# A change to a kernel

A Trainium2 kernel in raw Bass. Each change is traced through the code before it is run; then its result is given, and at the end why.

## The inputs

From the reference program:

~~~python
kernel_name = 'mk_lm_tower_d1_tok_ids1024_r4_ac8eb6'
~~~

The reference program's inputs, by name, type and shape:

~~~text
x: int32 [2, 2048]
L0_tok_emb: float32 [8000, 256]
L0_tok_wq: float32 [256, 256]
L0_tok_bq: float32 [256]
L0_tok_wk: float32 [256, 256]
L0_tok_bk: float32 [256]
L0_tok_wv: float32 [256, 256]
L0_tok_bv: float32 [256]
L0_tok_wo: float32 [256, 256]
L0_tok_bo: float32 [256]
L0_attn_f_in_w: float32 [1024, 256]
L0_attn_f_conv_w: float32 [512, 4]
L0_attn_f_conv_b: float32 [512]
L0_attn_f_xproj_w: float32 [48, 512]
L0_attn_f_dt_w: float32 [512, 16]
L0_attn_f_dt_b: float32 [512]
L0_attn_f_A_log: float32 [512, 16]
L0_attn_f_D: float32 [512]
L0_attn_f_out_w: float32 [256, 512]
L0_attn_b_in_w: float32 [1024, 256]
L0_attn_b_conv_w: float32 [512, 4]
L0_attn_b_conv_b: float32 [512]
L0_attn_b_xproj_w: float32 [48, 512]
L0_attn_b_dt_w: float32 [512, 16]
L0_attn_b_dt_b: float32 [512]
L0_attn_b_A_log: float32 [512, 16]
L0_attn_b_D: float32 [512]
L0_attn_b_out_w: float32 [256, 512]
L0_ffn_U1: float32 [256, 64]
L0_ffn_V1: float32 [64, 1024]
L0_ffn_b1: float32 [1024]
L0_ffn_U2: float32 [1024, 64]
L0_ffn_V2: float32 [64, 256]
L0_ffn_b2: float32 [256]
~~~

## The kernel

This version passes the check below. Parts that the changes do not touch are left out, as marked.

~~~python
import concourse.bass as bass
from concourse import mybir
from contextlib import ExitStack, contextmanager
import numpy as np
FP32 = mybir.dt.float32
F32R = mybir.dt.float32r
I32 = mybir.dt.int32
U32 = mybir.dt.uint32
ALU = mybir.AluOpType
ACT = mybir.ActivationFunctionType
AX = mybir.AxisListType
P = 128
B, S, D = 2, 2048, 256
T = B * S
VOCAB = 8000
H, DK = 16, 16
HG = 4
G = B * H // HG
HP = HG // 2
PARTS = 2
# ... lines 21 to 24 left out
CH = 512
NC = S // CH
NT = S // P
KD = D // P
VW = 32
LN_EPS = 1e-5
# ... lines 31 to 37 stand in the diff
def semaphores(nc):
    taken = []
    def sem(name, start=ONE):
        taken.append(nc.alloc_semaphore(name=name))
        if start:
            nc.sync.sem_inc(taken[-1], start)
        return taken[-1]
    yield sem
    nc.clear_and_free_semaphores(taken)
# ... lines 47 to 52 left out
def embed_and_project(nc, sem, x, emb, weights, biases, q_scr, k_scr, v_all):
    with ExitStack() as ctx:
        def sb(name, shape, dt):
            return ctx.enter_context(nc.sbuf_tensor(name, shape, dt))
        def pb(name, shape, dt):
            return ctx.enter_context(nc.psum_tensor(name, shape, dt))
        ident = sb("p_ident", [P, P], FP32)
        w_sb = [sb(f"p_w{n}", [P, KD, D], FP32) for n in "qkv"]
        b_col = [sb(f"p_b{n}", [P, KD], FP32) for n in "qk"]
        bv_row = sb("p_bv", [P, D], FP32)
# ... lines 63 to 67 left out
        rows = sb("p_rows", [P, 2, 4, D], FP32)
        hT = sb("p_hT", [P, 2, KD, CH], FP32)
        parts = [sb(f"p_parts{n}", [P, 2, PARTS, KD, CH], F32R) for n in "qk"]
        ps_t = pb("p_ps_t", [P, KD, CH], FP32)
        ps_qk = [pb(f"p_ps_{n}", [P, KD, CH], FP32) for n in "qk"]
        ps_v = pb("p_ps_v", [P, 4, D], FP32)
        ids_in = sem("ids_in")
        w_in = sem("w_in")
# ... lines 76 to 91 left out
        with nc.Block() as block:
            @block.sync
            def _(sp):
                sp.dma_start(ids_i[:, :], x.rearrange("b (n p) -> (b n) p", p=P)).then_inc(ids_in, 16)
                for w, src in zip(w_sb, weights):
                    sp.dma_start(w[:, :, :], src.rearrange("(k p) n -> p k n", p=P)).then_inc(w_in, 16)
                for bc, src in zip(b_col, biases):
                    sp.dma_start(bc[:, :], src.rearrange("(k p) -> p k", p=P),
                                 allow_slow_non_contiguous=True).then_inc(w_in, 16)
                sp.dma_start(bv_row[:, :], biases[2].partition_broadcast(P)).then_inc(w_in, 16)
                for b, c, n, buf in chunks(sp):
                    for a, scr in enumerate((q_scr, k_scr)):
                        sp.wait_ge(parts_ok[a], ONE + n + 1)
                        for i in range(PARTS):
                            dst = scr[i, bass.ds(b, 1), :, bass.ds(c * CH, CH)].rearrange("b (k p) s -> p (b k) s", p=P)
                            sp.dma_start(dst, parts[a][:, buf, i].bitcast(FP32)).then_inc(stored[a][buf], 16)
# ... lines 108 to 124 left out
            def _(pe):
                pe.wait_ge(ident_ok, ONE + 1)
                pe.wait_ge(ids_step, ONE + 4)
                nc.tensor.transpose(ps_t[:, 0, 0:NI], ids_f[:, 3], ident[0:NI, 0:NI]).then_inc(ids_col, 1)
                pe.sem_inc(rows_free, 2)
                pe.wait_ge(ids_ok, ONE + 1)
                pe.wait_ge(w_in, ONE + 96)
# ... lines 132 to 157 left out
            def _(act):
                act.wait_ge(w_in, ONE + 96)
                for b, c, n, buf in chunks(act):
                    act.wait_ge(ht_ps, ONE + n + 1)
                    nc.scalar.activation(hT[:, buf], ps_t[:, :, :], ACT.Copy).then_inc(ht_ok, 1)
                    for a in range(2):
                        act.wait_ge(mm_done[a], ONE + n + 1)
                        act.wait_ge(stored[a][buf], ONE + (n - buf) * 8 * PARTS)
                        for m in range(KD):
                            nc.scalar.activation(parts[a][:, buf, 0, m], ps_qk[a][:, m], ACT.Identity,
                                                 bias=b_col[a][:, m:m + 1]).then_inc(high_ok[a], 1)
            @block.vector
            def _(dve):
# ... lines 171 to 173 left out
                nc.vector.tensor_scalar(ids_f[:, 1], ids_f[:, 0], 0.0, float(VOCAB), ALU.is_lt, ALU.mult).then_inc(ids_step, 1)
                dve.wait_ge(ids_step, ONE + 2)
                nc.vector.tensor_tensor(ids_f[:, 2], ids_f[:, 0], ids_f[:, 1], ALU.add).then_inc(ids_step, 1)
# ... lines 177 to 180 left out
                dve.wait_ge(w_in, ONE + 96)
                for b, c, n, buf in chunks(dve):
# ... lines 183 to 190 left out
                    for g in range(H // HG):
                        cols = slice(g * HG * DK, (g + 1) * HG * DK)
# ... lines 193 to 197 left out
def attention(nc, sem, q_scr, k_scr, v_all, o_scr):
    with ExitStack() as ctx:
        def sb(name, shape, dt):
            return ctx.enter_context(nc.sbuf_tensor(name, shape, dt))
# ... lines 202 to 221 left out
        ones_first, ones_ok = sem("ones_first"), sem("ones_ok")
# ... lines 223 to 240 left out
        def slot(i):
# ... lines 242 to 259 left out
        with nc.Block() as block:
            @block.sync
            def _(sp):
                def load(g, buf, heads=range(HG), parts=range(len(Q_PART))):
                    for h in heads:
                        first, pair = h % 2 * (P // 2), h // 2
                        for stack, scr, part in ((k_st, k_scr, K_PART), (q_st, q_scr, Q_PART)):
                            src = scr.rearrange("a b (g h d) s -> a (b g) h d s", h=HG, d=DK)
                            for i in parts:
                                rows = src[part[i], bass.ds(g, 1), h].rearrange("g d s -> (g d) s")
                                dst = stack[first + i * DK:first + (i + 1) * DK, buf].bitcast(FP32)
                                if stack is k_st:
                                    sp.dma_start(dst[:, pair], rows).then_inc(loaded[buf][h], 16)
# ... lines 273 to 290 left out
                sp.wait_ge(ones_ok, ONE + 2)
# ... lines 292 to 311 left out
            def _(pool):
# ... lines 313 to 318 left out
                for i, first in enumerate((P // 4, 3 * P // 4)):
                    nc.gpsimd.memset(k_st[first:first + P // 4, 1].bitcast(FP32), 1.0).then_inc(ones_ok, 1)
                    pool.wait_ge(ones_ok, ONE + i + 1)
# ... lines 322 to 342 left out
            def _(pe):
# ... lines 344 to 347 left out
                def max_score(buf, c, i):
                    pair, st, tc, half = i // 32, i // 8 % 4, i // 2 % 4, i % 2
# ... lines 350 to 375 left out
                def values(buf, t, half):
                    cols = slice(half * CH // 2, (half + 1) * CH // 2)
# ... lines 378 to 429 left out
            def _(act):
                def copy_neg(m):
# ... lines 432 to 434 left out
                    nc.scalar.activation(neg_rows[:, 0], ps_n, ACT.Copy).then_inc(neg_h, 1)
                def copy_out(e):
                    act.wait_ge(pv_done, ONE + NT * e)
                    act.wait_ge(o_stored, ONE + 16 * HG * (e - 1))
                    nc.scalar.activation(o_sb[:, :], ps_o[:, :], ACT.Copy).then_inc(o_copied, 1)
                def chunk(g, c, first, with_neg):
                    e = g * NC + c
                    for t in range(NT):
                        if t >= PR or not first:
                            act.wait_ge(pv_done, ONE + e * NT + t - PR + 1)
                        for j in range(HG):
# ... lines 446 to 449 left out
                            nc.scalar.activation(probs[:, t % PR, HEADS[j]], turned(i), ACT.Exp, scale=float(DK) ** -0.5).then_inc(exped, 1)
                            if t == LAG - 1 and j == HG - 1 and not first:
                                copy_out(e)
                copy_neg(0)
                def body(g, buf, first, last):
                    chunk(g, 0, first, True)
# ... lines 456 to 462 left out
            def _(dve):
# ... lines 464 to 475 left out
                for first in (P // 4, 3 * P // 4):
                    nc.vector.memset(k_st[first:first + P // 4, 0].bitcast(FP32), 1.0).then_inc(ones_first, 1)
                with dve.Fori(0, G * NC) as m:
                    maxima(m)
def normalize(nc, dve, h, stats, mv, std, rstd, xn, sems, n):
    step, mv_ok, std_ok, xn_ok = sems
    for t in range(4):
        last = nc.vector.bn_stats(stats[:, t], h[:, t])
# ... lines 484 to 487 left out
        last = nc.vector.bn_aggr(mv[:, t], stats[:, t])
# ... lines 489 to 492 left out
    for t in range(4):
        last = nc.vector.tensor_scalar(xn[:, t], h[:, t], mv[:, t, 0:1], rstd[:, t:t + 1], ALU.subtract, ALU.mult)
# ... lines 495 to 498 left out
            for buf in range(2):
                yield b, j * 2 + buf, b * NC + j * 2 + buf, buf
NX = 2
NA = 2
# ... lines 503 to 512 stand in the diff
            return (held or ctx).enter_context(nc.sbuf_tensor("m_" + name, shape, dt))
        def ob(name, shape, dt):
            return ctx_out.enter_context(nc.sbuf_tensor("o_" + name, shape, dt))
        def pb(name, shape, dt):
            return ctx.enter_context(nc.psum_tensor("m_" + name, shape, dt))
        def s_(name):
            return sem("m_" + name, 0)
        STEPS = 2 * B * NC
        LAST = STEPS * TILES
        def where(s):
            z, b, p = s // (B * NC), s // NC % B, s % NC
            return z, b, p, (NC - 1 - p if z else p)
        ident = sb("ident", [P, P], FP32)
        win = sb("win", [P, KD, 2 * DI], FP32)
# ... lines 527 to 538 stand in the diff
        proj = sb("proj", [XPW, 2, CH], FP32)
        bt = sb("bt", [P, 2, NTB, DS], FP32)
        delta = sb("delta", [P, 2, ND, CH], FP32)
        du = sb("du", [P, ND, CH], FP32)
        dut = sb("dut", [P, 2, NTB, DI], FP32)
        carry = sb("carry", [P, DS, ND], FP32)
        ps_y = pb("ps_y", [P, ND, CH], FP32)
        ps_x = pb("ps_x", [P, NX, CH], FP32)
        ps_a = pb("ps_a", [P, NA, CH], FP32)
        o_w = ob("w", [P, KD, D], FP32)
        o_bias = ob("bias", [P, D], FP32)
# ... lines 550 to 555 left out
        h = ob("h", [P, 2, 4, D], FP32)
        h_xn = ob("xn", [P, 2, 4, D], FP32)
# ... lines 558 to 560 left out
        std, rstd = ob("std", [P, 4], FP32), ob("rstd", [P, 4], FP32)
        ps_h = ps_y.rearrange("p (a t) (k d) -> p a (t k) d", a=2, d=D)
        ps_t, ps_i = ps_x, ps_a
        cleared, ident_ok = sem("m_cleared"), sem("m_ident_ok")
        w_in, win_x, win_z, xn_in = s_("w_in"), s_("win_x"), s_("win_z"), [s_("xn_in0"), s_("xn_in1")]
# ... lines 566 to 572 stand in the diff
        stored = s_("stored")
        ow_in, eps_ok = sem("o_w_in"), sem("o_eps_ok")
        in_ok = [sem("o_in0"), sem("o_in1")]
        sums_in, pick_ok, spread_ok, inv_ps = sem("o_sums_in"), sem("o_pick_ok"), sem("o_spread_ok"), sem("o_inv_ps")
        inv_ok, on_ok, h_ps, hh_ok = sem("o_inv_ok"), sem("o_on_ok"), sem("o_h_ps"), sem("o_h_ok")
# ... lines 578 to 604 stand in the diff
        order = sorted(((u, j) for u in range(STEPS + 2) for j in PE_AT if exists(u, j)),
                       key=lambda x: (x[0] * TILES + PE_AT[x[1]][0], x[1]))
        by_act = [(u, j) for u, j in order if not (CONV <= j < YT or DELTA <= j < Z)]
# ... lines 608 to 623 stand in the diff
                eng.wait_ge(conved, u * ND + j - CONV + 1)
            elif DELTA <= j < Z:
                eng.wait_ge(delta_ok, u * ND + j - DELTA + 1)
            else:
                eng.wait_ge(taken, takes[u, j])
        def load_xn(s):
            z, b, p, c = where(s)
            if s >= 2:
                nc.sync.wait_ge(filled, number[s - 2, Z + NTB - 1] + 1)
            nc.sync.dma_start(xn[:, s % 2], xn_scr[b, :, c * CH:(c + 1) * CH].rearrange("(k p) s -> p k s", p=P)
                         ).then_inc(xn_in[s % 2], 16)
        def load_win_x(z):
            if z:
                nc.sync.wait_ge(filled, number[STEPS // 2 - 1, XH + ND - 1] + 1)
            nc.sync.dma_start(win[:, :, 0:DI], win_t[z][:, 0:DI].rearrange("(k p) m -> p k m", p=P)).then_inc(win_x, 16)
        def load_win_z(z):
            if z:
                nc.sync.wait_ge(filled, number[STEPS // 2 - 1, Z + NTB - 1] + 1)
            nc.sync.dma_start(win[:, :, DI:2 * DI], win_t[z][:, DI:2 * DI].rearrange("(k p) m -> p k m", p=P)).then_inc(win_z, 16)
        def store_c(s):
            nc.sync.wait_ge(taken, takes[s, PROJ])
            nc.sync.dma_start(c_scr[s % 2], proj[X_C:X_C + DS, s % 2]).then_inc(c_out, 16)
        def make_du(s, dts):
            nc.gpsimd.wait_ge(delta_ok, s * ND + dts[-1] + 1)
            nc.gpsimd.wait_ge(x_ok, s + 1)
            if s:
                nc.gpsimd.wait_ge(filled, number[s - 1, DUT + NTB - 1] + 1)
            for dt in dts:
                last = nc.gpsimd.tensor_tensor(du[:, dt], delta[:, s % 2, dt], xc[:, s % 2, dt], ALU.mult)
            last.then_inc(du_ok, 1)
        def fill(s, j, part):
            z, b, p, c = where(s if s < STEPS else 0)
            q, f = s % 2, number[s, j]
            bank = ps_a[:, f % NA]
# ... lines 658 to 673 stand in the diff
                for tb in range(NTB):
                    last = nc.tensor.transpose(bank[:, tb * P:(tb + 1) * P], zs[:, q, tb, dt * P:(dt + 1) * P], ident[:, :])
            elif j < YT:
                dt = j - CONV
# ... lines 678 to 690 stand in the diff
                    last = nc.tensor.transpose(bank[:, tb * DS:(tb + 1) * DS], proj[X_B:X_B + DS, q, tb * P:(tb + 1) * P],
# ... lines 692 to 698 stand in the diff
                if tb == 0:
                    nc.tensor.wait_ge(du_ok, (s + 1) * len(DU_AT))
                for dt in range(ND):
                    last = nc.tensor.transpose(bank[:, dt * P:(dt + 1) * P], du[:, dt, tb * P:(tb + 1) * P], ident[:, :])
            if final:
                last.then_inc(filled, 1)
        def take(s, j):
            z, b, p, c = where(s if s < STEPS else 0)
            q, f = s % 2, number[s, j]
            bank = ps_a[:, f % NA]
            if j == XH:
                if s:
                    nc.scalar.wait_ge(filled, number[s - 1, CONV + ND - 1] + 1)
                    nc.scalar.wait_ge(conved, s * ND)
                    nc.scalar.wait_ge(taken, takes[s - 1, XH + ND - 1])
                else:
                    nc.scalar.wait_ge(zero_ok, 1)
                kept = nothing[:, :, :] if p == 0 else xh[:, :, HB:2 * HB] if z else xh[:, :, CH:CH + HB]
                nc.scalar.activation(xh[:, :, HB + CH:] if z else xh[:, :, 0:HB], kept, ACT.Copy).then_inc(halo_ok, 1)
                nc.scalar.wait_ge(halo_ok, s + 1)
            nc.scalar.wait_ge(filled, f + 1)
            if j < CONV:
                nc.scalar.activation(xh[:, j, HB:HB + CH], bank, ACT.Copy).then_inc(taken, 1)
            elif j < PROJ:
                if j == YT and s > 2:
                    nc.scalar.wait_ge(stored, 16 * (s - 2))
                nc.scalar.activation(ysb[:, j - YT], bank, ACT.Copy).then_inc(taken, 1)
# ... lines 726 to 732 stand in the diff
                nc.scalar.activation(zs[:, q, j - Z], bank, ACT.Copy).then_inc(taken, 1)
            else:
                nc.scalar.activation(dut[:, q, j - DUT], bank, ACT.Copy).then_inc(taken, 1)
        def silu_x(s):
            nc.scalar.wait_ge(conved, (s + 1) * ND)
            for dt in range(ND):
                last = nc.scalar.activation(xc[:, s % 2, dt], xc[:, s % 2, dt], ACT.Silu, bias=cols[:, where(s)[0], 0, dt:dt + 1])
            last.then_inc(x_ok, 1)
        def silu_z(s):
            nc.scalar.wait_ge(taken, takes[s, Z + NTB - 1])
# ... lines 743 to 761 stand in the diff
        def take_conv(s, j):
# ... lines 763 to 790 stand in the diff
            load_win_x(0)
# ... lines 792 to 804 stand in the diff
                    for tap in range(DC - 1):
                        last = nc.vector.tensor_scalar(taps[:, z, dt, tap], ident[:, :], conv_w[:, z, dt, tap:tap + 1], None, ALU.mult)
                last.then_inc(taps_ok, 1)
        with nc.Block() as block:
            @block.sync
            def _(sp):
# ... lines 811 to 822 left out
                for s in range(2):
                    sp.wait_ge(x_stored[s], ONE + 16)
                    load_xn(s)
            @block.gpsimd
            def _(pool):
                identity(nc.gpsimd, ident[:, :], cleared, ident_ok)
# ... lines 829 to 831 left out
            def _(pe):
                def transposes(n):
                    pe.wait_ge(xn_ok, ONE + n + 1)
                    pe.wait_ge(t_ok, ONE + n)
                    for t in range(4):
                        for k in range(KD):
                            last = nc.tensor.transpose(ps_t[:, k, t * P:(t + 1) * P], h_xn[:, n % 2, t, k * P:(k + 1) * P], ident[:, :])
                    last.then_inc(t_ps, 1)
                def spread_inverse(n):
                    b, c = n // NC, n % NC
                    rows = slice(c * B * H, (c + 1) * B * H)
                    heads = P // DK
                    for m in range(KD):
                        first = b * H + m * heads
                        last = nc.tensor.matmul(ps_i[:, m], spread[rows, first:first + heads].rearrange("p h d -> p (h d)"), sums[rows, :],
# ... lines 847 to 870 left out
            def _(act):
                rows = B * H
                for q in range(NC):
                    act.dma_start(sums[q * rows:(q + 1) * rows, :],
                                  o_scr[:, :, DK, q * CH:(q + 1) * CH].rearrange("g h s -> (g h) s")).then_inc(sums_in, 16)
                act.wait_ge(eps_ok, ONE + 1)
                def root(n):
                    act.wait_ge(mv_ok, ONE + n + 1)
                    nc.scalar.activation(std[:, :], mv[:, :, 1], ACT.Sqrt, bias=eps[:, :]).then_inc(std_ok, 1)
                def turned(n):
# ... lines 881 to 884 left out
                    nc.scalar.activation(xt[:, buf], ps_t[:, :, :], ACT.Copy).then_inc(t_ok, 1)
                    act.dma_start(h_scr[n * 4:(n + 1) * 4].rearrange("t p d -> p t d"), h[:, buf]).then_inc(h_stored[buf], 16)
                    act.wait_ge(t_ok, ONE + n + 1)
                    act.dma_start(xn_scr[b, :, c * CH:(c + 1) * CH].rearrange("(k p) s -> p k s", p=P), xt[:, buf]).then_inc(x_stored[buf], 16)
                for n in range(CHUNKS + 1):
                    if n:
# ... lines 891 to 897 stand in the diff
                for buf in range(2):
                    act.wait_ge(h_stored[buf], ONE + 16 * CHUNKS // 2)
                    act.wait_ge(x_stored[buf], ONE + 16 * CHUNKS // 2)
            @block.vector
            def _(dve):
                def scale(n):
# ... lines 904 to 907 left out
                    nc.vector.tensor_tensor(o_n[:, n % 2], o_in[:, n % 2], ps_i[:, :, :], ALU.mult).then_inc(on_ok, 1)
                def norm(n):
# ... lines 910 to 913 left out
                    nc.vector.tensor_tensor(h[:, buf], ps_h[:, buf], o_bias[:, None, :].to_broadcast([P, 4, D]), ALU.add).then_inc(hh_ok, 1)
# ... lines 915 to 919 left out
                nc.vector.reduce_max(pick[:, :], ident.rearrange("p (c n) -> p n c", n=B * H), AX.X).then_inc(pick_ok, 1)
# ... lines 921 to 924 left out
                dve.wait_ge(ow_in, ONE + 32)
                for n in range(CHUNKS + 1):
                    if n < CHUNKS:
                        scale(n)
# ... lines 929 to 935 stand in the diff
        cb = sb("cb", [P, 2, CQ, CH], FP32, ctx_steps)
        bu = sb("bu", [P, NBU, NTB, DI], FP32, ctx_steps)
        da = sb("da", [P, NDA, CH], FP32, ctx_steps)
        hs = sb("hs", [P, NHS, CH], FP32, ctx_steps)
        g = sb("g", [P, NG, CH], FP32, ctx_steps)
        with nc.Block() as block:
            @block.sync
            def _(sp):
                def load_c(s, h):
                    n = s * (DS // CQ) + h
                    if n >= 2:
                        sp.wait_ge(g_ok, (n - 1) * CQ * ND)
                    if h == 0:
                        sp.wait_ge(c_out, 16 * (s + 1))
                    sp.dma_start(cb[:, n % 2], c_scr[s % 2, h * CQ:(h + 1) * CQ].partition_broadcast(P)).then_inc(c_in[n % 2], 16)
                def store_y(s):
# ... lines 952 to 969 stand in the diff
                        load_win_z(1)
                    if s + 1 < STEPS:
                        load_c(s + 1, 0)
                store_y(STEPS - 1)
                sp.wait_ge(stored, 16 * STEPS)
            @block.gpsimd
            def _(pool):
                for dts in DU_AT.values():
                    make_du(0, dts)
                for t in range(LAST):
                    s, k = divmod(t, TILES)
                    n = k // ND
                    quarter = s * (DS // CQ) + n // CQ
                    if k % (CQ * ND) == 0:
                        pool.wait_ge(c_in[quarter % 2], 16 * (quarter // 2 + 1))
                    if t >= NG:
                        pool.wait_ge(summed, t - NG + 1)
                    pool.wait_ge(h_ok, t + 1)
                    nc.gpsimd.tensor_tensor(g[:, t % NG], hs[:, t % NHS], cb[:, quarter % 2, n % CQ], ALU.mult).then_inc(g_ok, 1)
                    i = k % ND
                    z, p = where(s)[0], where(s)[2]
# ... lines 991 to 1000 stand in the diff
            def _(pe):
                def inject(t):
# ... lines 1003 to 1009 stand in the diff
                        last = nc.tensor.transpose(ps_x[:, t % NX, tb * P:(tb + 1) * P],
                                                   bu[:, (s * DS + n) % NBU, tb, i * P:(i + 1) * P], ident[:, :])
                    last.then_inc(bu_ps, 1)
                def add(t):
                    s, k = divmod(t, TILES)
                    n, i = divmod(k, ND)
                    if n == 0 and s:
                        pe.wait_ge(y_ok, (s - 1) * ND + i + 1)
                    pe.wait_ge(g_ok, t + 1)
                    for tb in range(NTB):
                        last = nc.tensor.matmul(ps_y[:, i, tb * P:(tb + 1) * P], g[:, t % NG, tb * P:(tb + 1) * P], ident[:, :],
# ... lines 1021 to 1031 stand in the diff
                    for part in range(parts[j]):
                        if (u - 1) * TILES + PE_AT[j][part] < 0:
                            fill(u, j, part)
                for t in range(LAST + LAG):
                    if t < LAST:
                        inject(t)
# ... lines 1038 to 1044 stand in the diff
                for j in range(YT, PROJ):
# ... lines 1046 to 1052 stand in the diff
                    s, n = divmod(m, DS)
                    if n == 0:
                        act.wait_ge(taken, takes[s, DUT + tb])
                    if by_dve(m) and tb == NTB - 1:
# ... lines 1057 to 1059 left out
                    nc.scalar.activation(bu[:, m % NBU, tb], dut[:, s % 2, tb], ACT.Copy, scale=bt[:, s % 2, tb, n:n + 1]).then_inc(bt_ok, 1)
                act.wait_ge(a_ok, 1)
                for tb in range(NTB):
                    turn(0, tb)
                for t in range(LAST):
                    s, k = divmod(t, TILES)
                    n, i = divmod(k, ND)
                    z, q = where(s)[0], s % 2
                    if k == 0:
                        act.wait_ge(delta_ok, (s + 1) * ND)
                    if s * DS + n + 1 < STEPS * DS:
                        turn(s * DS + n + 1, i)
                    if t >= NDA:
                        act.wait_ge(h_ok, t - NDA + 1)
                    nc.scalar.activation(da[:, t % NDA], delta[:, q, i], ACT.Exp, scale=a_cur[:, z, i, n:n + 1]).then_inc(da_ok, 1)
                    for u, j in due(ACT_AT, t):
                        act_stage(u, j)
                for j in range(YT, PROJ):
                    take(STEPS + 1, j)
            @block.vector
            def _(dve):
                def gate(s, i):
                    dve.wait_ge(z_ok, s + 1)
                    dve.wait_ge(summed, s * TILES + (DS - 1) * ND + i + 1)
                    gated = zs[:, s % 2, :, i * P:(i + 1) * P]
                    nc.vector.tensor_tensor(gated, ps_y[:, i].rearrange("p (t d) -> p t d", d=P), gated, ALU.mult).then_inc(y_ok, 1)
                def turn(m):
                    s, n = divmod(m, DS)
                    dve.wait_ge(taken, takes[s, DUT + NTB - 1])
                    if m >= NBU:
# ... lines 1090 to 1096 stand in the diff
                    s, k = divmod(t, TILES)
                    z, b, p, c = where(s)
                    n, i = divmod(k, ND)
                    rev = slice(None, None, -1) if z else slice(None)
                    if t >= NHS:
                        dve.wait_ge(g_ok, t - NHS + 1)
                        if i == 0 and where((t - NHS) // TILES)[2] < NC - 1:
                            dve.wait_ge(carry_ok, carries(t - NHS))
                    if p and i == 0:
                        dve.wait_ge(carry_ok, carries(t - TILES))
                    dve.wait_ge(da_ok, t + 1)
# ... lines 1108 to 1118 stand in the diff
                    gate(STEPS - 1, i)
def mamba_out_and_ffn(nc, sem, y_scr, ow_t, h_scr, u1, v1, b1, u2, v2, b2, out):
    NF = FF // P
    NY = 2 * DI // P
    NCH = T // CH
    with ExitStack() as ctx:
        def sb(name, shape, dt):
            return ctx.enter_context(nc.sbuf_tensor("ffn_" + name, shape, dt))
        def pb(name, shape, dt):
            return ctx.enter_context(nc.psum_tensor("ffn_" + name, shape, dt))
        ident = sb("ident", [P, P], FP32)
        wo = sb("wo", [P, NY, D], FP32)
# ... lines 1131 to 1134 left out
        wv2 = sb("v2", [2 * RK, D], FP32)
        bias2 = sb("b2", [P, D], FP32)
        eps = sb("eps", [P, 1], FP32)
        y = sb("y", [P, 2, NY, CH], FP32)
        h = sb("h", [P, 2, 4, D], FP32)
        xn = sb("xn", [P, 2, 4, D], FP32)
# ... lines 1141 to 1144 left out
        res = sb("res", [P, 2, 4, D], FP32)
# ... lines 1146 to 1148 left out
        ps_h = pb("ps_h", [P, 4, D], FP32)
# ... lines 1150 to 1152 left out
        def s_(name, start=ONE):
            return sem("ffn_" + name, start)
        w_in, cleared, ident_ok, eps_ok = s_("w_in"), s_("cleared"), s_("ident_ok"), s_("eps_ok")
        wo_in = s_("wo_in")
        y_in = [s_("y_in0"), s_("y_in1")]
        h_ps, h_ok = s_("h_ps"), s_("h_ok")
        step, mv_ok, std_ok, xn_ok = s_("step"), s_("mv_ok"), s_("std_ok"), s_("xn_ok")
        t_ps, t_ok, p_ps, p_ok = s_("t_ps"), s_("t_ok"), s_("p_ps"), s_("p_ok")
        g_ps, g_ok, q_ps, q_ok, o_ps = s_("g_ps"), s_("g_ok"), s_("q_ps"), s_("q_ok"), s_("o_ps")
        hb_ok, res_ok = s_("hb_ok"), s_("res_ok")
        stored = [s_("stored0"), s_("stored1")]
# ... lines 1164 to 1169 left out
        with nc.Block() as block:
# ... lines 1171 to 1183 left out
            def _(pool):
                identity(nc.gpsimd, ident[:, :], cleared, ident_ok)
                nc.gpsimd.memset(eps[:, :], LN_EPS).then_inc(eps_ok, 1)
            @block.tensor
            def _(pe):
# ... lines 1189 to 1203 left out
                def body(n, buf, last_chunk):
# ... lines 1205 to 1213 left out
                    def up(pair):
                        for half in range(2):
                            m, rows = 2 * pair + half, slice(half * RK, (half + 1) * RK)
# ... lines 1217 to 1241 left out
                pe.wait_ge(w_in, ONE + 9 * 16)
# ... lines 1243 to 1246 left out
            def _(act):
                def root(n):
                    act.wait_ge(mv_ok, ONE + n + 1)
                    nc.scalar.activation(std[:, :], mv[:, :, 1], ACT.Sqrt, bias=eps[:, :]).then_inc(std_ok, 1)
                def copy_t(n):
                    act.wait_ge(t_ps, ONE + n + 1)
                    nc.scalar.activation(xt[:, :, :], ps_t, ACT.Copy).then_inc(t_ok, 1)
                def body(n, buf, last_chunk):
                    act.wait_ge(p_ps, ONE + n + 1)
                    nc.scalar.activation(pt[:, :], ps_pq[:, :], ACT.Copy).then_inc(p_ok, 1)
                    for m in range(NF):
# ... lines 1258 to 1260 left out
                        nc.scalar.activation(hid[:, buf, m], ps_g[:, m % 4], ACT.Gelu_apprx_tanh,
                                             bias=bias1[:, m:m + 1]).then_inc(g_ok, 1)
                    act.wait_ge(q_ps, ONE + n + 1)
                    nc.scalar.activation(qt[:, :], ps_pq[:, :], ACT.Copy).then_inc(q_ok, 1)
# ... lines 1265 to 1269 left out
                act.dma_start(bias2[:, :], b2.partition_broadcast(P)).then_inc(w_in, 16)
                for half in range(2):
                    act.dma_start(wu1[:, :, half * RK:(half + 1) * RK], u1.rearrange("(k p) r -> p k r", p=P)).then_inc(w_in, 16)
                act.dma_start(bias1[:, :], b1.rearrange("(k p) -> p k", p=P), allow_slow_non_contiguous=True).then_inc(w_in, 16)
                for half in range(2):
                    act.dma_start(wv1[half * RK:(half + 1) * RK, :], v1).then_inc(w_in, 16)
                act.dma_start(wu2[:, :, :], u2.rearrange("(k p) r -> p k r", p=P)).then_inc(w_in, 16)
                for half in range(2):
                    act.dma_start(wv2[half * RK:(half + 1) * RK, :], v2).then_inc(w_in, 16)
                act.wait_ge(eps_ok, ONE + 1)
                act.wait_ge(w_in, ONE + 9 * 16)
# ... lines 1281 to 1286 left out
            def _(dve):
                def norm(n, buf):
                    dve.wait_ge(h_ps, ONE + n + 1)
                    dve.wait_ge(y_in[buf], ONE + (n - buf) * 24 + 48)
                    nc.vector.tensor_tensor(h[:, buf], ps_h[:, :, :], h[:, buf], ALU.add).then_inc(h_ok, 1)
# ... lines 1292 to 1294 left out
                    nc.vector.tensor_tensor(res[:, buf], h[:, buf], bias2[:, None, :].to_broadcast([P, 4, D]),
                                            ALU.add).then_inc(hb_ok, 1)
                def finish(n, buf):
                    dve.wait_ge(hb_ok, ONE + n + 1)
                    dve.wait_ge(o_ps, ONE + n + 1)
                    nc.vector.tensor_tensor(res[:, buf], ps_h[:, :, :], res[:, buf], ALU.add).then_inc(res_ok, 1)
# ... lines 1301 to 1304 left out
                dve.wait_ge(w_in, ONE + 9 * 16)
# ... lines 1306 to 1333 left out
def laid_out(name, value):
    if name.endswith("_in_w") or name.endswith("_dt_w"):
        return value.T
    if name.endswith("_xproj_w"):
        rows = np.zeros((XPW, DI), value.dtype)
        for first, part in ((X_DT, slice(0, R)), (X_DT2, slice(0, R)), (X_B, slice(R, R + DS)), (X_C, slice(R + DS, R + 2 * DS))):
# ... lines 1340 to 1357 left out
~~~

## The check

Each version is built for the chip and then run in the instruction-level simulator with its race detector on. The run must end, and the outputs must be finite and agree with the reference within bounds. A version can fail by a data race, a semaphore race, a deadlock, NaN or inf, wrong values, a read of memory that it has not written, or a refusal by the build. The simulator fills memory that was never written with NaN and refuses most reads of bytes that still belong to an earlier tile. The race detector takes semaphore waits and drains, with what follows from them, as order. Queue order serves between TensorE's matmuls and transposes, except in the row-tile case below; on another engine it does not order a compute instruction's write after an earlier compute instruction's read, whatever the distance. It also counts as data races, when nothing orders them, two engines on one PSUM bank and 32-partition quadrant, reads included; two matmuls from different row tiles of one tiling mode into one bank and quadrant; and two Pool instructions in which different Q7 cores both read or both write the same 16 partitions, the cores being counted from each operand's start partition. A wait on an engine's compute instruction covers its earlier compute instructions. Most reads of SBUF or PSUM bytes last written under another tensor's name are refused, padding included.

## Change 1, to the kernel above

~~~diff
--- before.py
+++ after.py
@@ -31,7 +31,7 @@
 DI, DS, DC, R = 512, 16, 4, 16
 ND = DI // P
 X_DT, X_B, X_C, X_DT2 = 0, 32, 64, 96
-XPW = X_DT2 + R
+XPW = X_DT2 + R + 1
 FF, RK = 1024, 64
 ONE = 1
 @contextmanager
@@ -503,10 +503,11 @@
 TILES = ND * DS
 NTB = CH // P
 NDA, NHS, NG, NBU = 9, 8, 5, 3
+HALF = CH // 2
+LIMIT = 44.0
 HB = DC - 1
 LAG = 4
 CQ = 2
-CAP = 20.0
 def attention_out_and_mamba(nc, sem, o_scr, wo, bo, h_scr, dirs, win_t, xp_t, dtw_t, xn_scr, y_scr, c_scr):
     with ExitStack() as ctx, ExitStack() as ctx_out, ExitStack() as ctx_steps:
         def sb(name, shape, dt, held=None):
@@ -527,12 +528,13 @@
         wxp = sb("wxp", [P, 2, ND, XPW], FP32)
         wdt = sb("wdt", [XPW, 2, DI], FP32)
         conv_w = sb("conv_w", [P, 2, ND, DC], FP32)
-        cols = sb("cols", [P, 2, 3, ND], FP32)
+        cols = sb("cols", [P, 2, 2, ND], FP32)
         a_cur = sb("a_cur", [P, 2, ND, DS], FP32)
+        ones = sb("ones", [P, 1], FP32)
         taps = sb("taps", [P, 2, ND, DC - 1, P], FP32)
         xn = sb("xn", [P, 2, KD, CH], FP32)
         xh = sb("xh", [P, ND, HB + CH + HB], FP32)
-        skip = sb("skip", [P, CH], FP32)
+        skip_d = sb("skip_d", [P, ND, P], FP32)
         nothing = sb("nothing", [P, ND, HB], FP32)
         xc = sb("xc", [P, 2, ND, CH], FP32)
         zs = sb("zs", [P, 2, NTB, DI], FP32)
@@ -566,7 +568,7 @@
         taps_ok, a_exp, a_ok = s_("taps_ok"), s_("a_exp"), s_("a_ok")
         filled, taken, conved = s_("filled"), s_("taken"), s_("conved")
         z_ok, x_ok, delta_ok, du_ok = s_("z_ok"), s_("x_ok"), s_("delta_ok"), s_("du_ok")
-        capped, e_ok, ln_ok, halo_ok = s_("capped"), s_("e_ok"), s_("ln_ok"), s_("halo_ok")
+        halo_ok = s_("halo_ok")
         c_out, c_in = s_("c_out"), [s_("c_in0"), s_("c_in1")]
         bt_ok, da_ok, bu_ps, h_ok, carry_ok = s_("bt_ok"), s_("da_ok"), s_("bu_ps"), s_("h_ok"), s_("carry_ok")
         g_ok, summed, y_ok = s_("g_ok"), s_("summed"), s_("y_ok")
@@ -578,27 +580,28 @@
         step, mv_ok, std_ok, xn_ok = sem("o_step"), sem("o_mv_ok"), sem("o_std_ok"), sem("o_xn_ok")
         t_ps, t_ok = sem("o_t_ps"), sem("o_t_ok")
         h_stored, x_stored = [sem("o_hs0"), sem("o_hs1")], [sem("o_xs0"), sem("o_xs1")]
-        skip_ok, skipped = s_("skip_ok"), s_("skipped")
+        skip_made, skipped = s_("skip_made"), s_("skipped")
+        ln_ok, e_ok, ones_ok = s_("ln_ok"), s_("e_ok"), s_("ones_ok")
         bt_dve, zero_ok = s_("bt_dve"), s_("zero_ok")
         XH, CONV, YT, PROJ, BT, DELTA, Z, DUT = 0, 4, 8, 12, 13, 14, 18, 22
         FILLS = 26
-        PE_AT = {XH: (-12, -11), XH + 1: (-6, -5), XH + 2: (-4, -3), XH + 3: (-2, -1),
-                 CONV: (2, 3, 4), YT: (5,), CONV + 1: (7, 8, 9), YT + 1: (10,), CONV + 2: (11, 12, 13), YT + 2: (14,),
-                 CONV + 3: (16, 17, 18), YT + 3: (19,), Z: (21, 22), PROJ: (25, 26, 27, 28),
-                 Z + 1: (29, 30), BT: (31,), Z + 2: (33, 34),
-                 DELTA: (37,), DELTA + 1: (37,), DELTA + 2: (44,), DELTA + 3: (44,),
-                 Z + 3: (50, 51), DUT: (54,), DUT + 1: (55,), DUT + 2: (56,), DUT + 3: (57,)}
-        SILU, SOFTPLUS = FILLS, FILLS + 2
-        ACT_AT = {XH: -6, XH + 1: 0, XH + 2: 2, XH + 3: 4, YT: 13, YT + 1: 18, YT + 2: 22, YT + 3: 25, SILU: 26,
-                  Z: 28, PROJ: 33, Z + 1: 35, BT: 36, Z + 2: 39, SOFTPLUS: 44, SOFTPLUS + 1: 50,
-                  Z + 3: 56, DUT: 59, DUT + 1: 60, DUT + 2: 61, DUT + 3: 62}
+        PE_AT = {XH: (-78, -77, -76, -76), XH + 1: (-75, -74, -73, -73), XH + 2: (-72, -71, -70, -69), XH + 3: (-68, -67, -66, -65),
+                 CONV: (-31, -30, -30, -29, -28, -28), CONV + 1: (-26, -26, -25, -24, -24, -23),
+                 CONV + 2: (-23, -22, -21, -21, -20, -19), CONV + 3: (-19, -18, -17, -17, -16, -15),
+                 PROJ: (0, 0, 1, 1, 2, 2, 3, 3), YT: (5,), YT + 1: (6,), BT: (7,),
+                 DELTA: (9,), DELTA + 1: (9,), DELTA + 2: (14,), DELTA + 3: (14,), YT + 2: (18,), YT + 3: (19,),
+                 Z: (20, 20, 21, 22), Z + 1: (22, 23, 24, 24), DUT: (25,), Z + 2: (26, 26, 27, 27), DUT + 1: (28,),
+                 Z + 3: (29, 30, 31, 31), DUT + 2: (32,), DUT + 3: (37,)}
+        SILU, SOFTPLUS = FILLS, FILLS + 1
+        ACT_AT = {XH: -70, XH + 1: -67, XH + 2: -63, XH + 3: -59, PROJ: 9, YT: 11, YT + 1: 12, BT: 13,
+                  SOFTPLUS: 15, SOFTPLUS + 1: 20, YT + 2: 24, YT + 3: 25, Z: 28, Z + 1: 30, DUT: 31, Z + 2: 34, DUT + 1: 35,
+                  Z + 3: 37, DUT + 2: 38, DUT + 3: 43, SILU: 56}
         JOIN = FILLS
-        DVE_AT = {CONV: 4, CONV + 1: 9, CONV + 2: 13, CONV + 3: 18,
-                  DELTA: 37, DELTA + 1: 38, JOIN: 42, JOIN + 1: 43,
-                  DELTA + 2: 44, DELTA + 3: 45, JOIN + 2: 48, JOIN + 3: 49}
-        DU_AT = {43: (0, 1), 49: (2, 3)}
+        DVE_AT = {CONV: -27, CONV + 1: -22, CONV + 2: -18, CONV + 3: -14,
+                  JOIN: 12, JOIN + 1: 12, JOIN + 2: 17, JOIN + 3: 17}
+        DU_AT = {14: (0, 1), 19: (2, 3)}
         GATE_AT = 2
-        SKIP_AT = (2, 5, 8, 13)
+        SKIP_AT = (1, 2, 1, 2)
         parts = {j: len(PE_AT[j]) for j in PE_AT}
         def exists(u, j):
             return 2 <= u if YT <= j < PROJ else u < STEPS
@@ -608,16 +611,18 @@
         number = {x: f for f, x in enumerate(order)}
         takes = {x: f + 1 for f, x in enumerate(by_act)}
         def due(at, slot):
-            found = [(u, j) for j, k in at.items() for u in range(STEPS + 2) if (u - 1) * TILES + k == slot]
+            found = [(u, j) for j, k in at.items() for u in range(-1, STEPS + 2) if (u - 1) * TILES + k == slot]
             return sorted(found, key=lambda x: x[1])
         CHUNKS = B * NC
         def carries(t):
             s, n = t // TILES, t % TILES // ND
             return (s // NC * (NC - 1) + s % NC) * DS + n + 1
         def by_dve(m):
-            return m % 2 == 1
+            return m % 4 != 0
+        def scaled_by_dve(m):
+            return sum(by_dve(x) for x in range(m + 1))
         def scaled_by_act(m):
-            return (m + 1) * NTB - (m + 1) // 2
+            return (m + 1) * NTB - scaled_by_dve(m)
         def evacuated(eng, f):
             u, j = order[f]
             if CONV <= j < YT:
@@ -658,16 +663,19 @@
             first, final = part == 0, part == parts[j] - 1
             if f >= NA and first:
                 evacuated(nc.tensor, f - NA)
+            half, k = divmod(part, max(parts[j] // 2, 1))
+            begin, end = k == 0, k == parts[j] // 2 - 1
+            t0, t1 = half * HALF, (half + 1) * HALF
             if j < CONV:
                 if j == XH and first:
                     nc.tensor.wait_ge(xn_in[q], 16 * (s // 2 + 1))
                     nc.tensor.wait_ge(win_x, 16 * (z + 1))
-                last = nc.tensor.matmul(bank, win[:, part, j * P:(j + 1) * P], xn[:, q, part], start=first, stop=final)
+                last = nc.tensor.matmul(bank[:, t0:t1], win[:, k, j * P:(j + 1) * P], xn[:, q, k, t0:t1], start=begin, stop=end)
             elif Z <= j < DUT:
                 tb = j - Z
                 if first:
                     nc.tensor.wait_ge(win_z, 16 * (z + 1))
-                last = nc.tensor.matmul(bank, xn[:, q, part, tb * P:(tb + 1) * P], win[:, part, DI:2 * DI], start=first, stop=final)
+                last = nc.tensor.matmul(bank[:, t0:t1], xn[:, q, k, tb * P:(tb + 1) * P], win[:, k, DI + t0:DI + t1], start=begin, stop=end)
             elif YT <= j < PROJ:
                 dt = j - YT
                 nc.tensor.wait_ge(y_ok, (s - 2) * ND + dt + 1)
@@ -678,13 +686,13 @@
                 if dt == 0 and first:
                     nc.tensor.wait_ge(taps_ok, z + 1)
                     nc.tensor.wait_ge(taken, takes[s, XH + ND - 1])
-                back = part + 1
+                back = k + 1
                 start = HB + back if z else HB - back
-                last = nc.tensor.matmul(bank, taps[:, z, dt, DC - 1 - back], xh[:, dt, start:start + CH], start=first, stop=final)
+                last = nc.tensor.matmul(bank[:, t0:t1], taps[:, z, dt, DC - 1 - back], xh[:, dt, start + t0:start + t1], start=begin, stop=end)
             elif j == PROJ:
                 if first:
                     nc.tensor.wait_ge(x_ok, s + 1)
-                last = nc.tensor.matmul(bank[0:XPW], wxp[:, z, part], xc[:, q, part], start=first, stop=final)
+                last = nc.tensor.matmul(bank[0:XPW, t0:t1], wxp[:, z, k], xc[:, q, k, t0:t1], start=begin, stop=end)
             elif j == BT:
                 nc.tensor.wait_ge(taken, takes[s, PROJ])
                 for tb in range(NTB):
@@ -692,7 +700,7 @@
                                                ident[X_B:X_B + DS, X_B:X_B + DS])
             elif j < Z:
                 dt = j - DELTA
-                rows = slice(X_DT2, X_DT2 + R) if dt % 2 else slice(X_DT, X_DT + R)
+                rows = slice(X_DT2, X_DT2 + R + 1) if dt % 2 else slice(X_DT, X_DT + R + 1)
                 last = nc.tensor.matmul(bank, wdt[rows, z, dt * P:(dt + 1) * P], proj[rows, q], start=True, stop=True)
             else:
                 tb = j - DUT
@@ -726,7 +734,7 @@
             elif j == PROJ:
                 if s >= 2:
                     nc.scalar.wait_ge(c_out, 16 * (s - 1))
-                nc.scalar.activation(proj[:, q], bank[0:XPW], ACT.Copy).then_inc(taken, 1)
+                nc.scalar.activation(proj[:, q], bank[0:XPW], ACT.Identity, bias=ones[0:XPW]).then_inc(taken, 1)
             elif j == BT:
                 nc.scalar.activation(bt[:, q].rearrange("p t n -> p (t n)"), bank[:, 0:NTB * DS], ACT.Copy).then_inc(taken, 1)
             elif j < DUT:
@@ -743,19 +751,23 @@
             nc.scalar.activation(zs[:, s % 2], zs[:, s % 2], ACT.Silu).then_inc(z_ok, 1)
         def softplus(s, half):
             dts = slice(half * 2, half * 2 + 2)
-            nc.scalar.wait_ge(capped, s * ND + half * 2 + 2)
-            nc.scalar.activation(delta[:, s % 2, dts], delta[:, s % 2, dts], ACT.Exp).then_inc(e_ok, 1)
+            f = number[s, DELTA + half * 2]
+            assert f % NA == 0
+            nc.scalar.wait_ge(filled, f + 2)
+            if s >= 2 and half == 0:
+                nc.scalar.wait_ge(du_ok, (s - 1) * len(DU_AT))
+            nc.scalar.activation(delta[:, s % 2, dts], ps_a[:, :, :], ACT.Exp).then_inc(e_ok, 1)
             nc.scalar.wait_ge(e_ok, s * 2 + half + 1)
             nc.scalar.activation(delta[:, s % 2, dts], delta[:, s % 2, dts], ACT.Ln, bias=1.0).then_inc(ln_ok, 1)
         def act_stage(s, j):
             if j == SILU:
-                if s < STEPS:
-                    silu_x(s)
-                if s:
+                if s + 1 < STEPS:
+                    silu_x(s + 1)
+                if s >= 1:
                     silu_z(s - 1)
                 nc.scalar.preload_act_table_set("natural_log_exp_and_others")
             elif j >= SOFTPLUS:
-                if s < STEPS:
+                if 0 <= s < STEPS:
                     softplus(s, j - SOFTPLUS)
             elif (s, j) in number:
                 take(s, j)
@@ -763,28 +775,22 @@
             z, b, p, c = where(s)
             q, f = s % 2, number[s, j]
             if s >= 2 and j == CONV:
-                nc.vector.wait_ge(summed, (s - 1) * TILES)
+                nc.vector.wait_ge(skipped, (s - 1) * ND)
+                nc.vector.wait_ge(du_ok, (s - 1) * len(DU_AT))
             nc.vector.wait_ge(filled, f + 1)
             dt = j - CONV
             nc.vector.scalar_tensor_tensor(out=xc[:, q, dt], in0=xh[:, dt, HB:HB + CH], scalar=conv_w[:, z, dt, DC - 1:DC],
                                            in1=ps_a[:, f % NA], op0=ALU.mult, op1=ALU.add).then_inc(conved, 1)
-        def cap(s, dt):
-            q, f = s % 2, number[s, DELTA + dt]
-            if s >= 2 and dt == 0:
-                nc.vector.wait_ge(du_ok, (s - 1) * len(DU_AT))
-            nc.vector.wait_ge(filled, f + 1)
-            nc.vector.tensor_scalar(delta[:, q, dt], ps_a[:, f % NA], cols[:, where(s)[0], 1, dt:dt + 1], CAP, ALU.add, ALU.min
-                                    ).then_inc(capped, 1)
         def join(s, dt):
             q, f = s % 2, number[s, DELTA + dt]
             nc.vector.wait_ge(ln_ok, s * 2 + dt // 2 + 1)
-            nc.vector.scalar_tensor_tensor(out=delta[:, q, dt], in0=ps_a[:, f % NA], scalar=cols[:, where(s)[0], 1, dt:dt + 1],
-                                           in1=delta[:, q, dt], op0=ALU.add, op1=ALU.max).then_inc(delta_ok, 1)
+            nc.vector.scalar_tensor_tensor(out=delta[:, q, dt], in0=delta[:, q, dt], scalar=LIMIT, in1=ps_a[:, f % NA],
+                                           op0=ALU.min, op1=ALU.max).then_inc(delta_ok, 1)
         def dve_stage(s, j):
+            if not 0 <= s < STEPS:
+                return
             if j >= JOIN:
                 join(s, j - JOIN)
-            elif j >= DELTA:
-                cap(s, j - DELTA)
             else:
                 take_conv(s, j)
         def load_constants():
@@ -792,13 +798,20 @@
             load_win_z(0)
             for z, w in enumerate(dirs):
                 nc.sync.dma_start(conv_w[:, z], w["conv_w"].rearrange("(k p) c -> p k c", p=P)).then_inc(w_in, 16)
-                for i, name in enumerate(("conv_b", "dt_b", "D")):
+                for i, name in enumerate(("conv_b", "D")):
                     nc.sync.dma_start(cols[:, z, i], w[name].rearrange("(k p) -> p k", p=P),
                                  allow_slow_non_contiguous=True).then_inc(w_in, 16)
                 nc.sync.dma_start(a_cur[:, z], w["A_log"].rearrange("(k p) n -> p k n", p=P)).then_inc(w_in, 16)
                 nc.sync.dma_start(wxp[:, z], xp_t[z]).then_inc(w_in, 16)
                 for first in (X_DT, X_DT2):
                     nc.sync.dma_start(wdt[first:first + R, z], dtw_t[z]).then_inc(w_in, 16)
+                    nc.sync.dma_start(wdt[first + R:first + R + 1, z], w["dt_b"].rearrange("(o n) -> o n", o=1)).then_inc(w_in, 16)
+        def make_skip(z):
+            if z == 0:
+                nc.vector.tensor_tensor(ones[:, :], ident[:, X_DT + R:X_DT + R + 1], ident[:, X_DT2 + R:X_DT2 + R + 1], ALU.add).then_inc(ones_ok, 1)
+            for dt in range(ND):
+                last = nc.vector.tensor_scalar(skip_d[:, dt], ident[:, :], cols[:, z, 1, dt:dt + 1], None, ALU.mult)
+            last.then_inc(skip_made, 1)
         def make_taps():
             for z in range(2):
                 for dt in range(ND):
@@ -891,7 +904,7 @@
                         turned(n - 1)
                     if n < CHUNKS:
                         root(n)
-                act.wait_ge(w_in, 16 * 16)
+                act.wait_ge(w_in, 16 * 18)
                 nc.scalar.activation(a_cur[:, :], a_cur[:, :], ACT.Exp).then_inc(a_exp, 1)
                 act.wait_ge(a_exp, 1)
                 nc.scalar.activation(a_cur[:, :], a_cur[:, :], ACT.Copy, scale=-1.0).then_inc(a_ok, 1)
@@ -929,7 +942,8 @@
                     if n:
                         norm(n - 1)
                     if n == 2:
-                        dve.wait_ge(w_in, 16 * 16)
+                        dve.wait_ge(w_in, 16 * 18)
+                        make_skip(0)
                         make_taps()
         ctx_out.close()
         ysb = sb("ysb", [P, ND, CH], FP32, ctx_steps)
@@ -952,18 +966,19 @@
                     z, b, p, c = where(s)
                     sp.wait_ge(taken, takes[s + 2, YT + ND - 1])
                     sp.dma_start(y_scr[z][b, :, c * CH:(c + 1) * CH].rearrange("(k p) s -> p k s", p=P), ysb[:, :]).then_inc(stored, 16)
+                load_xn(2)
                 store_c(0)
                 load_c(0, 0)
                 for s in range(STEPS):
                     load_c(s, 1)
-                    if s + 2 < STEPS:
-                        load_xn(s + 2)
-                    if s == STEPS // 2 - 2:
+                    if s == STEPS // 2 - 3:
                         load_win_x(1)
                     for h in range(2, DS // CQ):
                         load_c(s, h)
-                        if h == 6 and s + 1 < STEPS:
+                        if h == 3 and s + 1 < STEPS:
                             store_c(s + 1)
+                        if h == 6 and s + 3 < STEPS:
+                            load_xn(s + 3)
                     if s > 0:
                         store_y(s - 1)
                     if s == STEPS // 2 - 2:
@@ -991,10 +1006,6 @@
                     if i == ND - 1 and p < NC - 1:
                         first = t % NHS - (ND - 1)
                         nc.gpsimd.tensor_copy(carry[:, n, :], hs[:, first:first + ND, 0 if z else CH - 1]).then_inc(carry_ok, 1)
-                    if n == SKIP_AT[i]:
-                        if s or i:
-                            pool.wait_ge(skipped, s * ND + i)
-                        nc.gpsimd.tensor_scalar(skip[:, :], xc[:, s % 2, i], cols[:, where(s)[0], 2, i:i + 1], None, ALU.mult).then_inc(skip_ok, 1)
                     if k in DU_AT and s + 1 < STEPS:
                         make_du(s + 1, DU_AT[k])
             @block.tensor
@@ -1003,7 +1014,7 @@
                     s, k = divmod(t, TILES)
                     n, i = divmod(k, ND)
                     pe.wait_ge(bt_ok, scaled_by_act(s * DS + n))
-                    pe.wait_ge(bt_dve, (s * DS + n + 1) // 2)
+                    pe.wait_ge(bt_dve, scaled_by_dve(s * DS + n))
                     if t >= NX:
                         pe.wait_ge(h_ok, t - NX + 1)
                     for tb in range(NTB):
@@ -1021,11 +1032,11 @@
                                                 is_transpose=True, start=n == 0 and tb == 0,
                                                 stop=n == DS - 1 and tb == NTB - 1)
                     last.then_inc(summed, 1)
-                    if n == SKIP_AT[i] + 1:
-                        pe.wait_ge(skip_ok, s * ND + i + 1)
+                    if n == SKIP_AT[i]:
+                        pe.wait_ge(skip_made, where(s)[0] + 1)
                         for tb in range(NTB):
-                            last = nc.tensor.matmul(ps_y[:, i, tb * P:(tb + 1) * P], skip[:, tb * P:(tb + 1) * P], ident[:, :],
-                                                    is_transpose=True, start=False, stop=False)
+                            last = nc.tensor.matmul(ps_y[:, i, tb * P:(tb + 1) * P], xc[:, s % 2, i, tb * P:(tb + 1) * P],
+                                                    skip_d[:, i], start=False, stop=False)
                         last.then_inc(skipped, 1)
                 pe.wait_ge(taps_ok, 2)
                 for u, j in order:
@@ -1038,7 +1049,7 @@
                     if t >= LAG:
                         add(t - LAG)
                     if t < LAST:
-                        for part in range(DC):
+                        for part in range(2 * ND):
                             for u, j in due({j: k[part] for j, k in PE_AT.items() if part < len(k)}, t):
                                 if (u, j) in number:
                                     fill(u, j, part)
@@ -1046,7 +1057,8 @@
                     fill(STEPS + 1, j, 0)
             @block.scalar
             def _(act):
-                for slot in range(-2 * TILES, 0):
+                act.wait_ge(ones_ok, 1)
+                for slot in range(-3 * TILES, 0):
                     for u, j in due(ACT_AT, slot):
                         act_stage(u, j)
                 def turn(m, tb):
@@ -1090,7 +1102,7 @@
                         dve.wait_ge(bu_ps, (m - NBU + 1) * ND)
                     nc.vector.tensor_scalar(bu[:, m % NBU, NTB - 1], dut[:, s % 2, NTB - 1], bt[:, s % 2, NTB - 1, n:n + 1], None, ALU.mult
                                             ).then_inc(bt_dve, 1)
-                for slot in range(-2 * TILES, 0):
+                for slot in range(-3 * TILES, 0):
                     for u, j in due(DVE_AT, slot):
                         dve_stage(u, j)
                 for t in range(LAST):
@@ -1108,11 +1120,13 @@
                     dve.wait_ge(bu_ps, t + 1)
                     nc.vector.tensor_tensor_scan(hs[:, t % NHS, rev], da[:, t % NDA, rev], ps_x[:, t % NX, rev],
                                                  carry[:, n, i:i + 1] if p else 0.0, ALU.mult, ALU.add).then_inc(h_ok, 1)
+                    if t == LAST // 2:
+                        dve.wait_ge(skipped, STEPS // 2 * ND)
+                        make_skip(1)
                     if s and k in range(GATE_AT, GATE_AT + ND):
                         gate(s - 1, k - GATE_AT)
                     for u, j in due(DVE_AT, t):
-                        if u < STEPS:
-                            dve_stage(u, j)
+                        dve_stage(u, j)
                     if i == 1 and by_dve(s * DS + n + 1) and s * DS + n + 1 < STEPS * DS:
                         turn(s * DS + n + 1)
                 for i in range(ND):
~~~

### Trace

1. The hunks, in order.
 - XPW goes 112 to 113 (DI=512, ND=4). CAP goes; HALF=256 and LIMIT=44 arrive.
 - cols shrinks to 2 columns; ones [P,1] and skip_d [P,4,128] are new; skip goes.
 - Semaphores capped and skip_ok go; skip_made and ones_ok arrive; e_ok and ln_ok move.
 - PE_AT, ACT_AT, DVE_AT, DU_AT and SKIP_AT are rewritten; by_dve is now three of four.
 - fill splits matmuls into two column halves of bank ps_a[f%2]; DELTA uses 17 rows.
 - PROJ evacuation becomes Identity with bias ones; softplus reads PSUM directly; cap is removed.
 - dt_b is loaded into wdt row R; the w_in count is 288; make_skip is added.
 - load_xn, load_win_x and store_c move; skip runs on PE as a matmul with skip_d.

2. Space. NX=NA=2 banks and ps_y 4 banks are unchanged, 8 in all. SBUF per partition: skip_d 2048 replaces skip 2048; cols drops 32 bytes; wxp gains 2*4*4=32; ones adds little. Growth is negligible.

3. w_in. Per direction: conv_w 1, cols 2, a_cur 1, wxp 1, then two wdt loads and two bias loads = 9. Two directions give 18, and 16*18=288 matches both waits. The old count was 1+3+1+1+2=8, times 2=16, which agrees.

4. The bias row. wdt has 113 partitions; rows X_DT+R=16 and X_DT2+R=112 are now written by DMA. proj row 16 must be 1: the PROJ result there is wxp column 16 times xc, plus ones[16]. If that column is zero, row 16 becomes 0+ones[16]. laid_out builds np.zeros((XPW, DI)) and fills X_DT 0..15, X_DT2 96..111, X_B 32..47, X_C 64..79. Columns 16 and 112 therefore remain zero. Does ones spoil B and C rows? ones = ident[:,16]+ident[:,112], which is 1 only on partitions 16 and 112. The value is right everywhere.

5. Partition legality. DELTA operands start at partitions 0 and 96 with 17 rows, inside one 32-row group: 96..112 is legal. proj DMA c_out uses 64..79, unchanged. Both operands start at the same partition.

6. Is ident ready for ones on DVE? make_skip(0) runs at n==2 after the w_in wait; pick reads ident earlier on DVE, and make_taps read ident in the same place, so the ident wait stands earlier. ACT waits ones_ok>=1 before its stages, as DVE signals it. skip_d: last.then_inc(skip_made) covers the earlier three. PE waits skip_made >= z+1.

7. Row tiles and PSUM: do DELTA (row group 0, K=17, 32-row tile) and DELTA+1 (row group 96) collide? number decides the banks. Adjacent fills go to different banks if consecutive in order. At slot 9 both exist, sorted by j; f and f+1 differ mod 2. Then DELTA+2 at 14 follows directly. Previous occupants are evacuated: fill f waits evacuated(f-2). For DELTA+2 that is delta_ok of DELTA, which comes after its matmul. BT (row 32, transposes of 16 rows) at 7 precedes DELTA; DELTA at f waits f-2, and BT is f-1, in the other bank. DELTA+1 waits for BT's take. Ordered.

8. Order and `assert f % NA == 0`. order sorts by u*64+first PE_AT. Per-u sequences interleave: XH entries at -78 fall in the period of u-2's end or so, CONV -31 in u-1. The steady sequence within slot window 0..63 (slot of step s is relative to (u-1)*64): PROJ 0, YT 5, YT+1 6, BT 7, DELTA 9, 9, 14, 14, YT+2 18, YT+3 19, Z 20, Z+1 22, DUT 25, Z+2 26, DUT+1 28, Z+3 29, DUT+2 32, CONV(next) at 33, 38, 41, 45, DUT+3 37, XH of u+2 at 50, 53, 56, 60. DUT+3 37 lies between CONV 33 and 38. XH: -78 = -128+50. So XH(u+2) follows CONV(u+1). Total 26 per period, or 22 without YT (u<2).
 Initial: order begins XH(0) four (f 0..3), then slot -14..: u=0 -31 CONV(0), XH(1) at 64-78=-14. CONV(0) four at 4..7, XH(1) 8..11, then PROJ(0) 12. For u=0: no YT, BT 13, DELTA 14: even; DELTA+2 16. Period 22, even. u=2 on: PROJ, YT, YT+1, BT, DELTA at offset 4, DELTA+2 at 6: even. Periods for u<2 contain PROJ..DUT+3 14 entries plus CONV and XH 8: 22. Even. The last steps lose XH and CONV in fours; the YT-only units come last. Even throughout. DELTA goes to bank 0 and DELTA+1 to bank 1, so ps_a[:,:,:] matches dts order.

9. softplus waits filled >= f+2, meaning both filled. It reads PSUM on ACT while join reads PSUM on DVE: join waits ln_ok, whose wait covers ACT's earlier Exp read. While Exp reads both banks, PE must not write: the next fill f+2 waits delta_ok of f, which follows join. Ordered. join reads one bank on DVE while ACT's next reads the other bank? After join half 0, ACT softplus half 1 waits filled of DELTA+2 and +3, after both joins. Fine. The delta write: WAR against readers from step s-2: du_ok covers the Pool reader; da Exp on ACT reads delta itself, on the same engine. The scan reads da, not delta. ACT reads of delta[q] for s-2 precede on ACT; queue order does not order a write after an earlier read on another engine than TensorE. Earlier ACT da reads at step s-2: h_ok waits on ACT (t>=NDA) show DVE consumed da, so completion follows from da_ok through h_ok to act.wait_ge. Half 1 needs du_ok only at half==0, sufficient because the wait covers both entries.

10. Old cap removed: it carried du_ok, now in softplus. LIMIT: delta=max(min(ln(1+exp x),44),x). For exp overflow at x>88, inf is clamped to 44 and max gives x, but inf arises on the way; inputs are small projections. For ordinary x, softplus >= x. Values hold. Why min 44: the Ln table's range. Exp of x<20 is safe.

11. Column halves. start=True on the second half clears has_written bits for the whole bank; half 0 is already complete, since parts run k=0.. for half 0 then half 1. The data stays. parts: XH 4 gives half,k=divmod(part,2); CONV 6 gives 3; PROJ 8 gives 4; Z 4. final is last part. Single-part entries: max(0,1)=1, begin unused. Are part slots monotone and no interleaving into the same bank? Other fill's parts go to f+1, the other bank. Within one slot, parts loop range(8), ordering across entries by part: at slot 22, Z part 3 and Z+1 part 0: part 0 of Z+1 is issued before part 3 of Z. Z+1 first runs evacuated(f-2), where f-2 of Z+1 is YT+3, earlier. Then filled is incremented: Z final must precede Z+1 final; yes. Slot -23: CONV+1 parts 5 and CONV+2 part 0: CONV+2 waits conved CONV; fine. Slot -19: CONV+2 part 5, CONV+3 part 0: waits conved of CONV+1, whose final was slot -23. Fine.

12. Is the XH lead safe? XH(u) at -78 writes ps_a; take at -70 writes xh while step u-1 CONV (in slots of u-1: -95..-79) reads it. take XH waits filled CONV+3 and conved(s*ND) of s-1. Conv DVE at -14-64=-78. Good. CONV(u) at -31 after takes -59. xn: load_xn(s+3) at h==6 of step s waits filled[s+1,Z+3], which occurs in window u=s+1, slots s*64+31: PE step s slot 31. SP h=6 waits g_ok (n-1)*8 with n=8s+6: step s*64+40. Reasonable. XH(s+3) runs at slot (s+2)*64-78=s*64+50. It needs this load; order in SP before is load_c(s,6), fine. load_xn(2) waits filled[0,Z+3], slot -33, prelude; PE prelude handles slots below 0, and XH(2) at -14.

13. Could the prelude hang? PE prelude fills in order for entries with slot<0, per (u,j) over all parts. XH(2) at slot 64-78=-14 for u=2: (2-1)*64-78. XH(1) -78, XH(0) -142. Thus step 8's slots are corrected, not its order: prelude runs u=0 whole (slots -142..-27, with DELTA -55), CONV(1) -31, XH(2) -14..-4. order keys are u*64+slot, the same ordering: XH(0) -78, CONV(0) -31, XH(1) -14, PROJ(0) 0; consistent. ACT's prelude is -192..-1: XH(0) -134..-123; SILU with s=-1 at -128+56=-72, calls silu_x(0), after XH(0). u=-1 is in due. Then XH(1) -70.., PROJ(0) -55. DVE CONV(0) -91: needs XH taken. ACT's silu_x(0) at -72 waits conved 4: DVE -91..-78 waits PE fills, which need XH takes. Fine. But XH(1) take in ACT slots -70 before PROJ take -55; by_act is PE order, XH(1) then PROJ: same. Then Z(0) -36, DUT, SILU(0) at -8 : silu_x(1), needs CONV(1) slots -27..; XH(2) takes at -6. SILU at -8 precedes. Order of takes vs by_act: YT order for ACT 11,12,BT 13,24,25,Z 28,30,DUT 31,34,35,37,38,43 matches PE order. XH -70=58, 61, 65 (=next 1), 69 (5), before PROJ 9. Good.

14. Checking the tightest forward waits in a steady window.
 - PE slot 7 (BT) waits for YT taken at ACT 11, which needs h_ok 3 and bu_ps 4; PE has injected 0..7.
 - DVE slot 12 (join) waits ACT 15, which needs h_ok 7 and bu_ps 8: met.
 - PE slot 18 (YT+2) waits for join at DVE 17, which waits ACT 20: h_ok 12, bu_ps 16, met.
 - PE slot 20 (Z) waits ACT 24, whose turn needs bu_ps 20: inject runs before fill, so 21 are injected.
 - PE slot 41 (CONV+2) waits ACT 43: h_ok 35, met. No cycle shows.

15. Skip on PE. `xc[..]` as stationary and diagonal skip_d give out[time,channel]=xc*D, the transposed layout of ps_y. It runs at n=1 or 2, after n=0 set the bits, with start=False. take_conv(s) waits skipped (s-1)*4, covering step s-2, plus du_ok (s-1)*2 for the Pool reader. make_skip(1) at t=512 waits skipped 32, all of steps 0..7; PE step 8 waits skip_made 2. No old diagonal is read or overwritten early.

16. by_dve: m%4!=0 leaves m=0 and every step's first m to ACT, so the ACT prelude is complete; scaled_by_dve and scaled_by_act sum to 4(m+1). DVE starts at m=1.

17. DMA moves. store_c(s+1) at h==3 follows a wait for g_ok (8s+2)*8, so the loads of c_scr's earlier use have landed. load_win_x(1) at s=5 waits XH+3 of step 7, filled in window 4, and XH(8) waits win_x 32 in window 5. load_xn(s+3) waits Z of s+1 at PE slot 31; its reader is slot 50.

18. Forecast. The riskiest new access is softplus reading both ps_a banks at once; `assert f % NA == 0`, `filled, f + 2` and evacuated's delta_ok close it. Nothing traced fails; the remaining risk is in left-out lines and the dense schedule. A pass is expected.

Verdict before the run: it passes the check (chance of passing: 82 in 100).

### Result

The version passed the check. It also gave the right result on a Trainium2 chip.

## Why change 1 passed

A near version failed with a data race:

~~~text
PsumBankConflict: PSUM bank conflict (core 0): PE WRITE(m_ps_a) and the earlier Activation READ(m_ps_a) both use PSUM bank 6, partitions 0-31, and nothing orders them: the earlier instruction is Activation instruction #2248 and engine PE is only synchronized with Activation instructions through #2247.
Prior Instruction I-31605 : ACT Activation wait:S[m_filled]>=23 out=[dt.float32@m_zs_set+1536:[[4096, 128], [1, 512]]] in=[dt.float32@m_ps_a_set:[[1024, 128], [1, 512]], 0, 1, 0] func=ActivationFunctionType.Copy  update:S[m_taken]++1
[cut]
~~~

From that version to this one:

~~~diff
--- before.py
+++ after.py
@@ -591,5 +591,5 @@
                  PROJ: (0, 0, 1, 1, 2, 2, 3, 3), YT: (5,), YT + 1: (6,), BT: (7,),
                  DELTA: (9,), DELTA + 1: (9,), DELTA + 2: (14,), DELTA + 3: (14,), YT + 2: (18,), YT + 3: (19,),
-                 Z: (20, 20, 21, 22), Z + 1: (22, 23, 24, 24), DUT: (25,), Z + 2: (26, 26, 27, 28), DUT + 1: (29,),
+                 Z: (20, 20, 21, 22), Z + 1: (22, 23, 24, 24), DUT: (25,), Z + 2: (26, 26, 27, 27), DUT + 1: (28,),
                  Z + 3: (29, 30, 31, 31), DUT + 2: (32,), DUT + 3: (37,)}
         SILU, SOFTPLUS = FILLS, FILLS + 1
~~~

The weak point is counting. `number` and `takes` come from `order`, sorted by first PE slot and then by j, while ACT runs its takes in `ACT_AT` order. `evacuated` is right only where the two orders agree.

Here `DUT + 1: (28,)` precedes `Z + 3: (29, 30, 31, 31)`, as ACT slot 35 precedes 37. For step 0 that makes DUT+1 fill 22 and take 15, and Z+3 fill 23 and take 16. Fill 24 (DUT+2) then waits for `taken` 15, which really is the read of its bank.

In the near version both began at slot 29, and the tie by j put Z+3 first: fill 22, take 15. ACT still took DUT+1 first, so that increment brought `taken` to 15 while Z+3 was unread. The message agrees: the reader waits `m_filled` >= 23 and writes m_zs+1536, which is zs block 3, so it is Z+3's take; PE is synchronized only through #2247, and that read is #2248. The PE writer is not named; likely it is DUT+2's transposes, fill 24 in the same bank (6). From step 1 on, DUT+1's single part in slot 29 also raised `filled` before Z+3 had finished; step 0's fills run whole, one after another, in the PE prelude.

The counting rule comes from the code. That two engines may not share a bank and quadrant comes from the PSUM skill page and the message.

The trace in hindsight. The forecast was right. Step 13 decided it: ACT slots "DUT 31,34,35,37,38,43" do match PE order. Step 11 tested the order of finals only for Z and Z+1; it skipped DUT+1 between Z+2 and Z+3, where the near version broke, and step 18 named softplus as riskiest instead.

Step 11, "CONV+2 waits conved CONV": true only for step 0. Later, DUT+3 at slot 37 falls between CONV (33) and CONV+1 (38), so f-2 is DUT+3 and the wait is on `taken`, as step 14 itself has it.

Step 10's "inputs are small projections" and "the Ln table's range" are guesses; the pass shows these inputs are safe. Step 6's ident wait and step 14's ACT bu_ps counts rest on left-out lines.

To carry over. When a schedule table changes and waits use counts taken from one engine's sorted order, check that every producer finishes and every consumer runs in that same order, ties in the sort included.
